# A change to a kernel

A Trainium2 kernel in raw Bass. Each change is traced through the code before it is run; then its result is given, and at the end why.

## The inputs

From the reference program:

~~~python
kernel_name = 'mk_adj_preln_d2_adj_r2_fd6dc4'
~~~

The reference program's inputs, by name, type and shape:

~~~text
x: float32 [8, 1024, 256]
adj: int32 [8, 1024, 1024]
L0_gnn_attn_w: float32 [3, 512]
L0_gnn_attn_b: float32 [3]
L0_gnn_W1: float32 [3, 256, 1024]
L0_gnn_b1: float32 [3, 1024]
L0_gnn_W2: float32 [3, 1024, 256]
L0_gnn_b2: float32 [3, 256]
L0_gnn_g1: float32 [3, 256]
L0_gnn_beta1: float32 [3, 256]
L0_gnn_g2: float32 [3, 256]
L0_gnn_beta2: float32 [3, 256]
L1_gnn_W: float32 [256, 256]
L1_gnn_a: float32 [512, 1]
~~~

## The kernel

This version passes the check below. Parts that the changes do not touch are left out, as marked.

~~~python
import math
from contextlib import ExitStack
import concourse.bass as bass
from concourse import mybir
P = 128
BATCH, N, D = 8, 1024, 256
LAYERS, FF = 3, 1024
NT = N // P
KD = D // P
FT = FF // P
HALF = N // 2
HT = NT // 2
EPS = 1e-5
SLOPE = 0.2
NOEDGE = -1e30
W_SCALE = 64.0
NF = 2 * FT
LAG = 2
GRING = 3
ORDER = [(0, 0), (1, 0), (0, 1), (1, 1), (0, 2), (2, 0), (0, 3), (1, 2), (2, 1), (3, 0), (1, 3), (2, 2),
         (3, 1), (4, 0), (2, 3), (3, 2), (4, 1), (5, 0), (3, 3), (4, 2), (5, 1), (6, 0), (4, 3), (5, 2),
         (7, 0), (6, 1), (5, 3), (7, 1), (6, 2), (7, 2), (6, 3), (7, 3)]
STEPS = len(ORDER)
STEP_OF = {gl: k for k, gl in enumerate(ORDER)}
RAW_AT = {0: 1, 3: 2, 7: 3, 11: 4, 15: 5, 19: 6, 23: 7}
GAT_AT = {5: 0, 8: 1, 12: 2, 16: 3, 20: 4, 24: 5, 29: 6, 30: 7}
LATE = {2, 3, 4, 29}
VERY_LATE = {1, 6, 24, 30, 31}
AHEAD = {11, 15, 19, 23, 27}
END = 24
def is_gat(k):
    return ORDER[k][1] == LAYERS
def ffn_index(k):
    return sum(not is_gat(i) for i in range(k))
def bank_uses(k):
    return sum(8 if is_gat(i) else 12 for i in range(k))
def variant(q):
    return "late" if q in LATE else "very late" if q in VERY_LATE else "ahead" if q in AHEAD else "early"
MAX_FE = {2: (0,), 3: (1,), 4: (2,), 5: (3,), 6: (4, 5), 7: (6, 7)}
MAX_FL = {7: (0, 1), 8: (2, 3), 9: (4, 5), 10: (6, 7)}
MAX_FV = {15: (0, 1), 16: (2, 3), 17: (4, 5), 18: (6, 7)}
MAX_GE = {2: (0, 1), 3: (2, 3), 4: (4, 5), 5: (6, 7)}
MAX_AHEAD = {22: (0, 1), 23: (2, 3), END: (4, 5, 6, 7)}
ALL8 = tuple(range(NT))
ALL16 = tuple(range(2 * NT))
UNITS_FE = {9: (0, 1), **{8 + u: (u,) for u in range(2, 16)}}
UNITS_FL = {12: (0, 1), 13: (2,), 14: (3,), 15: (4, 5), 16: (6,), 17: (7,), 18: (8, 9), 19: (10,),
            20: (11,), 21: (12, 13), 22: (14,), 23: (15,)}
UNITS_FV = {19: (0, 1), 20: (2, 3), 21: (4, 5), 22: (6, 7), 23: (8, 9), END: (10, 11, 12, 13, 14, 15)}
UNITS_FC = {9 + i: (2 * i, 2 * i + 1) for i in range(8)}
UNITS_GE = {6: (0, 1), 7: (2, 3), END: tuple(range(4, 16))}
UNITS_GA = {4: (0, 1), 5: (2, 3), 6: (4, 5), 7: (6, 7), END: tuple(range(8, 16))}
SHIFT_FE = {7: (0, 1, 2, 3), 11: (4,), 12: (5,), 13: (6,), 14: (7,)}
SHIFT_FL = {10: (0, 1), 11: (2, 3), 13: (4,), 14: (5,), 15: (6,), 16: (7,)}
SHIFT_FV = {18: (0, 1), 19: (2, 3), 20: (4, 5), 21: (6, 7)}
SHIFT_FC = {7: (0, 1, 2, 3), 9: (4, 5), 10: (6, 7)}
SHIFT_GE = {5: (0, 1, 2, 3), 7: (4, 5, 6, 7)}
SHIFT_GA = {0: (0, 1), 1: (2, 3), 2: (4, 5), 3: (6, 7)}
def prep_tables(k):
    q = k + 1
    if q >= STEPS:
        return dict(col=None, ct=None, s1=None, sj=None, row={}, units={}, shift={})
    v = variant(q)
    if v == "ahead":
        return dict(col=None, ct=None, s1=None, sj=None, row={}, units=UNITS_GA, shift=SHIFT_GA)
    if v == "early":
        if is_gat(k):
            return dict(col=None, ct=-1, s1=0, sj=1, row=MAX_GE, units=UNITS_GE, shift=SHIFT_GE)
        if q + 1 in AHEAD:
            return dict(col=None, ct=-1, s1=0, sj=1, row=MAX_FE, units=UNITS_FC, shift=SHIFT_FC)
        return dict(col=None, ct=-1, s1=0, sj=1, row=MAX_FE, units=UNITS_FE, shift=SHIFT_FE)
    if v == "late":
        return dict(col=3, ct=4, s1=5, sj=6, row=MAX_FL, units=UNITS_FL, shift=SHIFT_FL)
    if not is_gat(k):
        return dict(col=None, ct=12, s1=13, sj=14, row=MAX_FV, units=UNITS_FV, shift=SHIFT_FV)
    return dict(col=END, ct=END, s1=END, sj=END, row={END: ALL8}, units={END: ALL16}, shift={END: ALL8})
def build(nc, x, adj, attn_w, attn_b, W1, b1, W2, b2, g1, beta1, g2, beta2, gatW, gata, out):
    f32, f16, bf16, i32 = mybir.dt.float32, mybir.dt.float16, mybir.dt.bfloat16, mybir.dt.int32
    ALU, ACT = mybir.AluOpType, mybir.ActivationFunctionType
# ... lines 80 to 82 left out
    w_scratch = nc.dram_tensor("w_scratch", (LAYERS, P, 4 * 2048), f16).ap()
    ctx = ExitStack()
    with ctx:
        def sb(name, shape, dt=f32):
            return ctx.enter_context(nc.sbuf_tensor(name, shape, dt))
        def ps(name, shape, dt=f32):
            return ctx.enter_context(nc.psum_tensor(name, shape, dt))
        def sem(name):
            return ctx.enter_context(nc.semaphore(name))
# ... lines 92 to 94 left out
        xx = sb("xx", [P, 3, NT, D + 2])
        xc = sb("xc", [P, 2, NT, D])
        wb = sb("wb", [P, 4, 2048], f16)
        hT = sb("hT", [P, 2, KD, N], f16)
# ... lines 99 to 109 left out
        b2r = sb("b2r", [P, LAYERS, D], bf16)
# ... lines 111 to 120 left out
        sc = sb("sc", [P, 4, 2, NT])
        s1 = sb("s1", [P, NT])
        um = sb("um", [P, 2, NT])
        M = sb("M", [P, NT])
# ... lines 125 to 129 left out
        dgm = sb("dgm", [P, NT])
        csum = sb("csum", [P, D])
        junk = sb("junk", [P, 2, D], bf16)
        den = sb("den", [P, NT])
# ... lines 134 to 137 left out
        ve = sb("ve", [P, 4, NT])
        ng = sb("ng", [P, 4, NT])
        rs = sb("rs", [P, 4, NT])
        nb = sb("nb", [P, 4, NT])
        mjf = mj[:, :, :].rearrange("p a n -> p (a n)")
        xg = mjf[:, 0:4 * D].bitcast(f32).rearrange("p (a d) -> p a d", a=2)
        xgT = mjf[:, 4 * D:8 * D].bitcast(f16).rearrange("p (a k n) -> p a k n", a=2, k=KD)
        hTf = hT[:, :, :, :].rearrange("p a k n -> p (a k n)")
        v2, vn, va = (hTf[:, i * 4 * D:(i + 1) * 4 * D].bitcast(f32).rearrange("p (r d) -> p r d", r=2)
                      for i in range(3))
        nm2 = nm[:, 2, :, :].rearrange("p t n -> p (t n)")
        adjf = adjst[:, :, :].rearrange("p a n -> p (a n)").bitcast(f32)
        adj0 = pw[:, :, :].rearrange("p t n -> p (t n)").bitcast(i32).rearrange("p (t n) -> p t n", t=NT)
        def x1_of(g):
            if g < 6:
                return adjf.rearrange("p (t d) -> p t d", t=NT)
            return nm2[:, (g - 6) * 4096:(g - 5) * 4096].bitcast(f32).rearrange("p (t d) -> p t d", t=NT)
        OB = [ps(f"OB{i}", [P, 512]) for i in range(2)]
        FB = [ps(f"FB{i}", [P, 512]) for i in range(2)]
        RB = ps("RB", [P, N])
        TH = ps("TH", [P, KD, 2 * P])
        TP = ps("TP", [P, KD, 2 * P])
        THf = TH[:, :, :].rearrange("p a b -> p (a b)")
        TPf = TP[:, :, :].rearrange("p a b -> p (a b)")
        TPb = TPf.bitcast(bf16)
        const_ready = sem("const_ready")
        aw_ready = sem("aw_ready")
        raw_ready = sem("raw_ready")
        w0_ready = sem("w0_ready")
# ... lines 167 to 217 left out
        max_done = sem("max_done")
# ... lines 219 to 228 left out
        csc_done = sem("csc_done")
# ... lines 230 to 235 left out
        aff_done = [sem(f"aff_done{i}") for i in range(2)]
# ... lines 237 to 241 left out
        def layer(k):
            return ORDER[k][1]
        def weight_loads(k):
            ls = [layer(i) for i in range(k + 1) if not is_gat(i)]
            return sum(ls[i] != ls[i - 1] for i in range(1, len(ls)))
        def glo(n):
            return (glo_odd if n % 2 else glo_even), n // 2 + 1
        def second_done(n):
            if n % FT == FT - 1:
                return f2_done, 2 * (n // FT + 1)
            return s2_done, n + 1 - (n + 1) // FT
        def slot(k):
            return ORDER[k][0] % 3
        def fi(k):
            return ffn_index(k)
        def next_of(k):
            g, l = ORDER[k]
            return STEP_OF[(g, l + 1)] if l < 2 else None
        RAW_STEP = {g: STEP_OF[(g, 0)] for g in range(BATCH)}
        GAT_STEP = {g: STEP_OF[(g, 3)] for g in range(BATCH)}
        block = ctx.enter_context(nc.Block())
        @block.sync
        def _(sp):
            def load_x(g):
                if g > 0:
                    sp.wait_ge(nm_done, 8 * (g - 1) + 1)
                for h in range(2):
                    sp.dma_start(xx[:, g % 3, HT * h:HT * (h + 1), 0:D],
                                 x_v[g][:, HT * h:HT * (h + 1), :]).then_inc(x0_ready, 16)
            def load_adj(g, t):
                if 8 * (g - 1) + t >= 2:
                    sp.wait_ge(nm_done, 8 * g + t - 1)
                sp.dma_start(adjst[:, t % 2, :], adj_v[g][:, t, :]).then_inc(adj_ready[t % 2], 16)
            def load_adj0(i):
                sp.dma_start(adj0[:, 2 * i:2 * i + 2, :], adj_v[0][:, 2 * i:2 * i + 2, :]).then_inc(adj0_ready[i], 16)
            def load_gb(gb, g, beta, l, s):
                sp.dma_start(gb[:, 0, :], g[l].partition_broadcast(P)).then_inc(s, 16)
                sp.dma_start(gb[:, 1, :], beta[l].partition_broadcast(P)).then_inc(s, 16)
# ... lines 280 to 292 left out
            def store_piece(i):
                l, m = 1 + i // 2, i % 2
                sp.wait_ge(piece_lo, i + 1)
                sp.dma_start(w_scratch[l][:, m * 4096:(m + 1) * 4096], nm2[:, 4096:8192].bitcast(f16))\
                    .then_inc(w_stored, 16)
            def start():
# ... lines 299 to 306 left out
                for i in range(1, NT // 2):
                    load_adj0(i)
                raw0 = nm2.bitcast(f32)
                sp.dma_start(raw0[:, 0:2048].rearrange("p (k f) -> p k f", k=KD),
                             W1[0].rearrange("(k p) f -> p k f", p=P)).then_inc(w0_ready, 16)
                sp.dma_start(raw0[:, 2048:4096].rearrange("p (f d) -> p f d", f=FT),
                             W2[0].rearrange("(f p) d -> p f d", p=P)).then_inc(w0_ready, 16)
                st1 = xc[:, 1, :, :].rearrange("p t d -> p (t d)")
                sp.dma_start(st1[0:LAYERS * FT, 1920:2048], b1.rearrange("l (f p) -> (l f) p", p=P))\
                    .then_inc(raw_ready, 16)
# ... lines 317 to 321 left out
                load_gb(gb2, g2, beta2, 0, gb2_ready)
            def step(k):
                g, l = ORDER[k]
                if l < LAYERS and k > 0:
                    sp.wait_ge(aff_done[1], 8 * fi(k))
                    load_gb(gb2, g2, beta2, l, gb2_ready)
                if k in GAT_AT:
                    gg = GAT_AT[k]
                    if gg < 6:
                        sp.wait_ge(nm_done, 8 * (max(r for a, r in RAW_AT.items() if a < k) + 1))
                        if gg > 0:
                            sp.wait_ge(out_done, 128 * gg)
                    else:
                        sp.wait_ge(nms_done, 8 * (GAT_STEP[5] + 1))
                        sp.wait_ge(x1_done, 8 * gg)
                    if gg > 0:
                        sp.wait_ge(dg_step, 9 * gg)
                    sp.dma_start(dgi[:, :], adj[gg].rearrange("i j -> (i j)")[0:N * N:N + 1]
                                 .rearrange("(t p) -> p t", p=P), allow_slow_non_contiguous=True)\
                        .then_inc(dg_ready, 16)
                    sp.dma_start(x1_of(gg), x_v[gg]).then_inc(x1_ready, 16)
                if k in RAW_AT:
                    r = RAW_AT[k]
                    if r >= 3:
                        sp.wait_ge(agg_done, 8 * GAT_STEP[r - 3] + 8)
# ... lines 347 to 359 left out
                if l == LAYERS:
                    for t in range(NT):
                        sp.wait_ge(o_ready, 8 * g + t + 1)
                        sp.dma_start(out_v[g][:, t, :], x1_of(g)[:, t, :]).then_inc(out_done, 16)
                else:
                    later = [i for i in range(k + 1, STEPS) if not is_gat(i)]
                    if later:
                        ln = layer(later[0])
                        sp.wait_ge(aff_done[0], 8 * fi(k) + 8)
                        load_gb(gb1, g1, beta1, ln, gb1_ready)
                        if layer(k) != ln:
                            sp.wait_ge(w0_stored, 16)
                            if ln > 0 and later[0] == STEP_OF[(0, ln)]:
                                sp.wait_ge(w_stored, 32 * ln)
                            sp.wait_ge(f2_done, HT * fi(k) + HT)
                            sp.dma_start(wb[:, :, :].rearrange("p a b -> p (a b)"), w_scratch[ln])\
                                .then_inc(w_ready, 16)
# ... lines 377 to 381 left out
        def _(pool):
# ... lines 383 to 407 left out
            def ln_rstd(kind, i, j):
                n = 4 * i + j + 1
                c = slice(2 * j, 2 * j + 2)
                pool.wait_ge(st_done[kind], 8 * i + 2 * j + 2)
                pool.tensor_scalar(ve[:, kind, c], mv[:, kind, c, 1], 1.0, EPS,
                                   op0=ALU.mult, op1=ALU.add).then_inc(eps_done[kind], 1)
                pool.tensor_scalar(ng[:, kind, c], mv[:, kind, c, 0], -1.0, 0.0,
                                   op0=ALU.mult, op1=ALU.add).then_inc(eps_done[kind], 1)
                pool.wait_ge(eps_done[kind], 2 * n)
                pool.tensor_tensor(out=rs[:, kind, c], in0=ve[:, kind, c], in1=mhalf[:, :], op=ALU.pow)\
                    .then_inc(pow_done[kind], 1)
                pool.wait_ge(pow_done[kind], n)
                pool.tensor_tensor(out=nb[:, kind, c], in0=ng[:, kind, c], in1=rs[:, kind, c],
                                   op=ALU.mult).then_inc(nb_done[kind], 1)
            def affine(kind, k, t):
                gb, s = ((gb1, gb1_ready), (gb2, gb2_ready))[kind]
                v = xc[:, k % 2, t, :]
                o = (v, xx[:, slot(k), t, 0:D])[kind]
                n = 8 * fi(k) + t + 1
                if t == 0:
                    pool.wait_ge(s, 32 * (fi(k) + 1))
                pool.wait_ge(norm_done[kind], n)
                pool.tensor_tensor(out=v, in0=v, in1=gb[:, 0, :], op=ALU.mult).then_inc(mul_done[kind], 1)
                pool.wait_ge(mul_done[kind], n)
                pool.tensor_tensor(out=o, in0=v, in1=gb[:, 1, :], op=ALU.add).then_inc(aff_done[kind], 1)
            def self_edges(g, t):
                pool.wait_ge(nm_done, 8 * g + t + 1)
                d = nm[:, g % 3, t, t * P:(t + 1) * P]
                pool.tensor_tensor(out=d, in0=d, in1=notib[:, :], op=ALU.mult).then_inc(dfix_done, 1)
            def g_low(k, n):
                i = NF * fi(k) + n
                pool.wait_ge(ghi_done, i + 1)
                pool.tensor_tensor(out=gT[:, i % GRING, 1, :], in0=g32[:, :], in1=gT[:, i % GRING, 0, :],
                                   op=ALU.subtract).then_inc(glo_odd, 1)
            def x1_add(g, t):
                if t == 0:
                    pool.wait_ge(x1_ready, 16 * (g + 1))
                pool.wait_ge(aff_done[1], 8 * fi(STEP_OF[(g, 2)]) + t + 1)
                v = x1_of(g)[:, t, :]
                pool.tensor_tensor(out=v, in0=v, in1=xx[:, g % 3, t, 0:D], op=ALU.add).then_inc(x1_done, 1)
            def final(g, t):
                pool.wait_ge(elu_sum, 8 * g + t + 1)
                v = x1_of(g)[:, t, :]
                pool.tensor_tensor(out=v, in0=v, in1=va[:, t % 2, :], op=ALU.add).then_inc(o_ready, 1)
            def tail(k):
                ln_rstd(LN2, fi(k), 2)
                ln_rstd(LN2, fi(k), 3)
                for t in range(HT, NT):
                    affine(LN2, k, t)
            def ffn_step(k):
                i = fi(k)
                raw, gat = RAW_AT.get(k), GAT_AT.get(k)
                def x1_pair(j):
                    if gat is not None:
                        x1_add(gat, 2 * j)
                        x1_add(gat, 2 * j + 1)
                if k > 0 and not is_gat(k - 1):
                    tail(k - 1)
                if k + 1 in VERY_LATE and raw is not None:
                    for j in range(NT // 2):
# ... lines 468 to 473 left out
                        self_edges(raw, 2 * j + 1)
                elif k + 1 in VERY_LATE:
                    x1_pair(0)
                    x1_pair(1)
                    ln_rstd(LN1, i, 0)
                    affine(LN1, k, 0)
                    affine(LN1, k, 1)
                    x1_pair(2)
                    x1_pair(3)
                    ln_rstd(LNG, gat, 0)
                    ln_rstd(LN1, i, 1)
                    affine(LN1, k, 2)
                    affine(LN1, k, 3)
                    ln_rstd(LNG, gat, 1)
                    ln_rstd(LNG, gat, 2)
                    ln_rstd(LN1, i, 2)
                    affine(LN1, k, 4)
                    affine(LN1, k, 5)
                    ln_rstd(LNG, gat, 3)
                else:
                    for j in range(NT // 2 - 1):
                        ln_rstd(LN1, i, j)
                        affine(LN1, k, 2 * j)
                        affine(LN1, k, 2 * j + 1)
                        x1_pair(j)
                ln_rstd(LN1, i, 3)
                early = k + 1 not in VERY_LATE
                for n in range(NF):
                    if n % 2 == 1:
                        g_low(k, n)
                    if n == 1:
                        affine(LN1, k, 6)
                        affine(LN1, k, 7)
                        if early:
                            x1_pair(3)
                    if raw is not None and early:
                        if n in (1, 3, 5, 7):
                            ln_rstd(LNR, raw, n // 2)
                        if n in (3, 5, 7, 9):
                            self_edges(raw, n - 3)
                            self_edges(raw, n - 2)
                    if gat is not None and early and n in (1, 3, 5, 7):
                        ln_rstd(LNG, gat, n // 2)
                    if n == 11:
                        ln_rstd(LN2, i, 0)
                    if n == 13:
                        ln_rstd(LN2, i, 1)
# ... lines 521 to 524 left out
            def gat_step(k):
                g = ORDER[k][0]
                gat = GAT_AT.get(k)
                if not is_gat(k - 1):
                    tail(k - 1)
                if gat is not None:
# ... lines 531 to 538 left out
            def link(n, ins):
                ins.then_inc(b2_step, 1)
                pool.wait_ge(b2_step, n)
# ... lines 542 to 554 left out
            def gat_weight():
                gwf = hTf[:, 0:1024].bitcast(f32)
                gwh, gwl = (gw[:, i, :, :].rearrange("p k d -> p (k d)") for i in range(2))
                pool.tensor_scalar(gwf, gwf, W_SCALE, 0.0, op0=ALU.mult, op1=ALU.add).then_inc(gw_step, 1)
                pool.wait_ge(gw_step, 1)
                pool.tensor_copy(gwh, gwf).then_inc(gw_step, 1)
                pool.wait_ge(gw_step, 2)
                pool.tensor_tensor(out=gwl, in0=gwf, in1=gwh, op=ALU.subtract).then_inc(gw_step, 1)
# ... lines 563 to 576 left out
        def _(act):
# ... lines 578 to 591 left out
            def normalise_pair(kind, k, j):
                normalise(kind, k, 2 * j)
                normalise(kind, k, 2 * j + 1)
            def ht_high(k, j):
                act.wait_ge(ht_done, 4 * fi(k) + j + 1)
                if j == 0 and k == 0:
                    act.wait_ge(gw_step, 3)
                if j == 0 and k > 0 and is_gat(k - 1):
                    act.wait_ge(o_ready, 8 * (ORDER[k - 1][0] + 1))
                act.activation(hT[:, 0, :, 2 * P * j:2 * P * (j + 1)], TH[:, :, :], ACT.Copy)\
                   .then_inc(hth_done, 1)
# ... lines 603 to 619 left out
            def exps(q, u):
                h, jt = divmod(u, NT)
                act.wait_ge(x_done, 16 * q + u + 1)
                v = pw[:, jt, h * HALF:(h + 1) * HALF]
                act.activation(v, v, ACT.Exp, bias=sj2[:, q % 2, jt:jt + 1]).then_inc(exp_done, 1)
            def r2_copy(q):
                act.wait_ge(row1_done, q + 1)
                l = layer(q)
                if l < LAYERS:
                    act.activation(r2s[:, :], RB[:, :], ACT.Identity, bias=nab[:, l:l + 1],
                                   scale=-(1.0 - SLOPE)).then_inc(r2_done, 1)
                else:
                    act.activation(r2s[:, :], RB[:, :], ACT.Copy, scale=-(1.0 - SLOPE)).then_inc(r2_done, 1)
            def shifted_mask(q, it):
                act.wait_ge(cc_done, 2 * q + it // HT + 1)
                act.activation(nms[:, it, :], nm[:, slot(q), it, :], ACT.Identity, bias=cc[:, it:it + 1])\
                   .then_inc(nms_done, 1)
            def gat_pair(g, j):
                act.wait_ge(pt_done, 4 * g + j + 1)
                act.activation(xgT[:, 0, :, :], TP[:, :, :], ACT.Copy).then_inc(pth_done, 1)
            def gat_values(g, j):
                act.wait_ge(wh_done, 4 * g + j + 1)
                act.activation(xx[:, g % 3, 2 * j:2 * j + 2, 0:D], THf[:, :].rearrange("p (a d) -> p a d", a=2),
                               ACT.Copy, scale=1.0 / W_SCALE).then_inc(wv_done, 1)
            def elu(g, t):
                act.wait_ge(elu_min, 8 * g + t + 1)
                act.activation(vn[:, t % 2, :], vn[:, t % 2, :], ACT.Exp).then_inc(elu_exp, 1)
                act.activation(va[:, t % 2, :], v2[:, t % 2, :], ACT.Relu, scale=rden[:, t:t + 1])\
                   .then_inc(elu_max, 1)
            def piece_high(i):
                act.wait_ge(piece_ready, 16 * (i + 1))
                if i > 0:
                    act.wait_ge(w_stored, 16 * i)
                act.activation(nm2[:, 4096:6144].bitcast(f16), nm2[:, 0:4096].bitcast(f32), ACT.Copy,
                               scale=W_SCALE).then_inc(piece_hi, 1)
            def opening(k):
                tabs = prep_tables(k)
                low = k > 0 and not is_gat(k - 1)
                for u in range(NT, 2 * NT):
                    exps(k, u)
                    if u == NT + 2 and tabs["s1"] == 0:
                        r2_copy(k + 1)
                    if low and u in (NT + 2, NT + 3, NT + 4, NT + 5):
                        normalise(LN2, k - 1, u - (NT + 2) + HT)
            def shifts(k, at):
                for it in prep_tables(k)["shift"].get(at, ()):
                    shifted_mask(k + 1, it)
            def closing(k):
                if k + 1 < STEPS:
                    if prep_tables(k)["s1"] == END:
                        r2_copy(k + 1)
                    shifts(k, END)
                    for u in range(NT):
                        exps(k + 1, u)
            def ffn_step(k):
# ... lines 675 to 698 left out
                for n in range(NF):
# ... lines 700 to 718 left out
                    shifts(k, 8 + n)
                    if raw is not None and early and n in (2, 4, 6, 8):
                        normalise_pair(LNR, raw, n // 2 - 1)
                    if k + 2 in AHEAD and n == 12:
                        r2_copy(k + 2)
                    if gat is not None and early:
                        if n in (2, 4, 6, 8):
                            if n == 2:
                                act.wait_ge(max_done, 8 * (k + 1) + 8)
                            normalise_pair(LNG, gat, n // 2 - 1)
                        if n in (4, 6, 8, 10):
# ... lines 730 to 737 left out
            def gat_step(k):
                g = ORDER[k][0]
                tabs = prep_tables(k)
                gat = GAT_AT.get(k)
                opening(k)
                for t in range(NT):
                    elu(g, t)
                    if tabs["s1"] == t and t > 0:
                        r2_copy(k + 1)
                    shifts(k, t)
                    if gat is not None:
                        if t == 5:
                            act.wait_ge(max_done, 8 * k + 8)
                            normalise_pair(LNG, gat, 0)
                        if t == 6:
                            gat_pair(gat, 0)
                            normalise_pair(LNG, gat, 1)
                        if t == 7:
                            gat_values(gat, 0)
                            gat_pair(gat, 1)
                            normalise_pair(LNG, gat, 2)
                if gat is not None:
                    gat_values(gat, 1)
                    gat_pair(gat, 2)
                    normalise_pair(LNG, gat, 3)
# ... lines 763 to 769 left out
            for m in range(2):
                act.wait_ge(w0_ready, 32)
                act.activation(wb[:, 2 * m, :], nm2.bitcast(f32)[:, 2048 * m:2048 * (m + 1)], ACT.Copy,
                               scale=W_SCALE).then_inc(w0_hi, 1)
            for it in range(NT):
# ... lines 775 to 777 left out
            for k in range(STEPS):
                if is_gat(k):
                    gat_step(k)
                else:
                    ffn_step(k)
        @block.vector
        def _(dve):
            col_count = [0]
            def statistics(kind, i, tiles, src):
                for t in tiles:
                    if 8 * i + t >= 2:
                        dve.wait_ge(st_done[kind], 8 * i + t - 1)
                    dve.bn_stats(st[:, kind, t % 2, :], src[:, t, 0:D]).then_inc(bs_done[kind], 1)
                for t in tiles:
                    dve.wait_ge(bs_done[kind], 8 * i + t + 1)
                    dve.bn_aggr(mv[:, kind, t, :], st[:, kind, t % 2, :]).then_inc(st_done[kind], 1)
            def residual1(k, t):
# ... lines 795 to 799 left out
                if t == 0 and k >= 2:
                    dve.wait_ge(aff_done[1], 8 * (i - 1) if is_gat(k - 1) else 8 * max(i - 1, 0))
                dve.scalar_tensor_tensor(out=xc[:, k % 2, t, :], in0=o[:, 0:D], scalar=rden[:, t:t + 1],
                                         in1=xx[:, slot(k), t, 0:D], op0=ALU.mult, op1=ALU.add)\
# ... lines 804 to 806 left out
            def residual2(k, t):
                i = fi(k)
                dve.wait_ge(f2_done, HT * i + t // 2 + 1)
                dve.wait_ge(aff_done[0], 8 * i + t + 1)
                v = xc[:, k % 2, t, :]
                o = OB[(t % HT) // 2][:, (t % 2) * D:(t % 2 + 1) * D]
                ins = dve.scalar_tensor_tensor(out=v, in0=o, scalar=1.0 / W_SCALE, in1=v, op0=ALU.mult,
                                               op1=ALU.add)
                if t % 2 == 1:
                    ins.then_inc(ob_free, 1)
            def statistics2(k, j):
                dve.wait_ge(ob_free, bank_uses(k) + NT + j + 1)
                statistics(LN2, fi(k), (2 * j, 2 * j + 1), xc[:, k % 2, :, :])
            def scores(q, t):
                g, l = ORDER[q]
                src = xx[:, g % 3, t, 0:D]
                if l == 0:
                    dve.wait_ge(norm_done[LNR], 8 * g + t + 1)
                elif l == LAYERS:
                    dve.wait_ge(wv_done, 4 * g + t // 2 + 1)
                else:
                    dve.wait_ge(aff_done[1], 8 * fi(STEP_OF[(g, l - 1)]) + t + 1)
                n = scores_made[0]
                scores_made[0] += 1
                if n > 0:
                    dve.wait_ge(si_done, n)
                dve.tensor_tensor_reduce(out=junk[:, 0, :], in0=src, in1=aw[:, l, 0, :], scale=1.0,
                                         scalar=0.0, op0=ALU.mult, op1=ALU.add,
                                         accum_out=sc[:, q % 4, 1, t:t + 1]).then_inc(si_done, 1)
                if n > 0:
                    dve.wait_ge(sc_done, n)
                dve.tensor_tensor_reduce(out=junk[:, 1, :], in0=src, in1=aw[:, l, 1, :], scale=1.0,
                                         scalar=0.0, op0=ALU.mult, op1=ALU.add,
                                         accum_out=sc[:, q % 4, 0, t:t + 1]).then_inc(sc_done, 1)
            scores_made = [0]
            def col(ins):
                col_count[0] += 1
                ins.then_inc(col_step, 1)
                return col_count[0]
            def columns(q):
                v = sc[:, q % 4, :, :]
                dve.wait_ge(si_done, scores_made[0])
                dve.wait_ge(sc_done, scores_made[0])
                n = col(dve.tensor_copy(c3[:, :, 0, :], v))
                dve.wait_ge(col_step, n)
                n = col(dve.tensor_tensor(out=cr[:, :, :], in0=v, in1=c3[:, :, 0, :], op=ALU.subtract))
                dve.wait_ge(col_step, n)
                n = col(dve.tensor_copy(c3[:, :, 1, :], cr[:, :, :]))
                dve.wait_ge(col_step, n)
                dve.tensor_tensor(out=c3[:, :, 2, :], in0=cr[:, :, :], in1=c3[:, :, 1, :],
                                  op=ALU.subtract).then_inc(c3_done, 1)
            def cT_copy(q):
                dve.wait_ge(ct_done, q + 1)
                dve.tensor_copy(cT[:, :], TPb[0:64, 0:P]).then_inc(cT_done, 1)
            def constants(q):
                l = layer(q)
                dve.tensor_scalar(sj8[:, q % 2, :], sc[:, q % 4, 0, :], 1.0 - SLOPE, None, ALU.mult)
                dve.tensor_scalar(sj2[:, q % 2, :], sc[:, q % 4, 0, :], SLOPE, None, ALU.mult)
                if l < LAYERS:
                    ins = dve.tensor_scalar(s1[:, :], sc[:, q % 4, 1, :], ab[:, l:l + 1], None, ALU.add)
                else:
                    ins = dve.tensor_copy(s1[:, :], sc[:, q % 4, 1, :])
                dve.wait_ge(col_step, col(ins))
            def row_max(q, t):
                g, l = ORDER[q]
                if t == 0:
                    dve.wait_ge(rowj_done, q + 1)
                    if l == LAYERS:
                        dve.wait_ge(dg_step, 9 * g + 9)
                    if q - 1 in GAT_AT and is_gat(q - 1):
                        dve.wait_ge(wh_done, 4 * GAT_AT[q - 1] + 4)
                if l == 0:
                    dve.wait_ge(dfix_done, 8 * g + t + 1)
                n = 8 * q + t
                if n >= 2:
                    dve.wait_ge(max_done, n - 1)
                dve.tensor_tensor_reduce(out=mj[:, n % 2, :], in0=RB[:, :], in1=nm[:, g % 3, t, :],
                                         scale=1.0, scalar=-3e38, op0=ALU.add, op1=ALU.max,
                                         accum_out=M[:, t:t + 1]).then_inc(max_done, 1)
            def shift_columns(q, h):
                c = slice(HT * h, HT * (h + 1))
                dve.wait_ge(max_done, 8 * q + HT * (h + 1))
                if layer(q) == LAYERS:
                    dve.tensor_scalar(ef[:, ORDER[q][0] % 2, c], M[:, c], NOEDGE / 2, None, ALU.is_lt)
                n = col(dve.tensor_tensor(out=um[:, 0, c], in0=s1[:, c], in1=M[:, c], op=ALU.add))
                dve.wait_ge(col_step, n)
                n = col(dve.scalar_tensor_tensor(out=um[:, 1, c], in0=um[:, 0, c], scalar=SLOPE,
                                                 in1=um[:, 0, c], op0=ALU.mult, op1=ALU.max))
                dve.wait_ge(col_step, n)
                dve.tensor_tensor(out=cc[:, c], in0=s1[:, c], in1=um[:, 1, c], op=ALU.subtract)\
                   .then_inc(cc_done, 1)
            def score(q, u):
                h, jt = divmod(u, NT)
                half = slice(h * HALF, (h + 1) * HALF)
                dve.wait_ge(mt_done, 16 * q + u + 1)
                dve.scalar_tensor_tensor(out=pw[:, jt, half], in0=r2s[:, half],
                                         scalar=sj8[:, q % 2, jt:jt + 1],
                                         in1=RB[:, (u % 2) * HALF:(u % 2 + 1) * HALF],
                                         op0=ALU.max, op1=ALU.add).then_inc(x_done, 1)
            def ht_low(k, j):
                dve.wait_ge(hth_done, 4 * fi(k) + j + 1)
                cols = slice(2 * P * j, 2 * P * (j + 1))
                dve.tensor_tensor(out=hT[:, 1, :, cols], in0=TH[:, :, :], in1=hT[:, 0, :, cols],
                                  op=ALU.subtract).then_inc(htl_done, 1)
            def g_low(k, n):
                i = NF * fi(k) + n
                dve.wait_ge(ghi_done, i + 1)
                dve.tensor_tensor(out=gT[:, i % GRING, 1, :], in0=FB[i % 2][:, :], in1=gT[:, i % GRING, 0, :],
                                  op=ALU.subtract).then_inc(glo_even, 1)
            def edges(g, t):
                if g == 0:
                    dve.wait_ge(adj0_ready[t // 2], 16)
                    src = adj0[:, t, :]
                else:
                    dve.wait_ge(adj_ready[t % 2], 16 * (4 * (g - 1) + t // 2 + 1))
                    src = adjst[:, t % 2, :]
                dve.tensor_scalar(nm[:, g % 3, t, :], src, 0.0, NOEDGE, ALU.is_equal, ALU.mult)\
                   .then_inc(nm_done, 1)
            def raw_statistics(g, j):
                if j == 0:
                    dve.wait_ge(x0_ready, 32 * (g + 1))
                statistics(LNR, g, (2 * j, 2 * j + 1), xx[:, g % 3, :, :])
            def gat_statistics(g, j):
                dve.wait_ge(x1_done, 8 * g + 2 * j + 2)
                statistics(LNG, g, (2 * j, 2 * j + 1), x1_of(g))
            def gat_edges(g):
                dve.wait_ge(dg_ready, 16 * (g + 1))
                dve.tensor_scalar(dgm[:, :], dgi[:, :], 0.0, NOEDGE, ALU.is_equal, ALU.mult)\
                   .then_inc(dg_step, 1)
                dve.wait_ge(dg_step, 9 * g + 1)
                for t in range(NT):
                    d = nm[:, g % 3, t, t * P:(t + 1) * P]
                    dve.scalar_tensor_tensor(out=d, in0=ident[:, :], scalar=dgm[:, t:t + 1], in1=d,
                                             op0=ALU.mult, op1=ALU.add).then_inc(dg_step, 1)
            def gat_low(g, j):
                dve.wait_ge(pth_done, 4 * g + j + 1)
                dve.tensor_tensor(out=xgT[:, 1, :, :], in0=TP[:, :, :], in1=xgT[:, 0, :, :],
                                  op=ALU.subtract).then_inc(ptl_done, 1)
            def gat_sum(g):
                dve.wait_ge(cs_done, g + 1)
                dve.tensor_copy(csum[:, :], TPf[:, 0:D]).then_inc(csc_done, 1)
            def elu_a(k, t):
                g = ORDER[k][0]
                n = 8 * g + t + 1
                dve.wait_ge(agg_done, 8 * k + t + 1)
                if t == 0:
                    dve.wait_ge(csc_done, g + 1)
                o = OB[t % 2]
                if n > 2:
                    dve.wait_ge(o_ready, n - 2)
                e = ef[:, g % 2, t:t + 1]
                dve.scalar_tensor_tensor(out=den[:, t:t + 1], in0=e, scalar=float(N), in1=o[:, D:D + 1],
                                         op0=ALU.mult, op1=ALU.add).then_inc(den_done, 1)
                dve.scalar_tensor_tensor(out=v2[:, t % 2, :], in0=csum[:, :], scalar=e,
                                         in1=o[:, 0:D], op0=ALU.mult, op1=ALU.add)\
                   .then_inc(ob_free, 1)
                dve.wait_ge(den_done, n)
                dve.reciprocal(rden[:, t:t + 1], den[:, t:t + 1]).then_inc(rden_done, 1)
                dve.wait_ge(rden_done, 8 * k + t + 1)
                dve.wait_ge(ob_free, bank_uses(k) + t + 1)
                dve.tensor_scalar(vn[:, t % 2, :], v2[:, t % 2, :], rden[:, t:t + 1], 0.0, ALU.mult,
                                  ALU.min).then_inc(elu_min, 1)
            def elu_b(k, t):
                n = 8 * ORDER[k][0] + t + 1
                dve.wait_ge(elu_exp, n)
                dve.wait_ge(elu_max, n)
                dve.scalar_tensor_tensor(out=va[:, t % 2, :], in0=vn[:, t % 2, :], scalar=-1.0,
                                         in1=va[:, t % 2, :], op0=ALU.add, op1=ALU.add)\
                   .then_inc(elu_sum, 1)
            def piece_low(i):
                dve.wait_ge(piece_hi, i + 1)
                dve.scalar_tensor_tensor(out=nm2[:, 6144:8192].bitcast(f16), in0=nm2[:, 0:4096].bitcast(f32),
                                         scalar=W_SCALE, in1=nm2[:, 4096:6144].bitcast(f16), op0=ALU.mult,
                                         op1=ALU.subtract).then_inc(piece_lo, 1)
            def mask_rows(q, tiles):
                for t in tiles:
                    row_max(q, t)
                    if t % HT == HT - 1:
                        shift_columns(q, t // HT)
            def tile_scores(k, at):
                if k == 0 or is_gat(k - 1) or next_of(k - 1) is None:
                    return
                if k + 1 in LATE:
                    tiles = {2: (4, 5), 3: (6, 7)}.get(at, ())
                else:
                    tiles = {2: (4,), 3: (5,), 4: (6,), 5: (7,)}.get(at, ())
                for t in tiles:
                    scores(next_of(k - 1), t)
            def before(k):
                if prep_tables(k)["ct"] == -1:
                    cT_copy(k + 1)
                    constants(k + 1)
            def prepare(k, at):
                tabs = prep_tables(k)
                tile_scores(k, at)
                if tabs["col"] == at:
                    columns(k + 1)
                if tabs["ct"] == at:
                    cT_copy(k + 1)
                    constants(k + 1)
                mask_rows(k + 1, tabs["row"].get(at, ()))
            def early_columns(k):
                if k + 2 < STEPS and variant(k + 2) == "early":
                    columns(k + 2)
            def finish(k):
                tabs = prep_tables(k)
                q = k + 1
                if q >= STEPS:
                    return
                if tabs["col"] == END:
                    columns(q)
                    cT_copy(q)
                    constants(q)
                mask_rows(q, tabs["row"].get(END, ()))
                for u in tabs["units"].get(END, ()):
                    score(q, u)
            def unit_scores(k, at):
                for u in prep_tables(k)["units"].get(at - 1, ()):
                    score(k + 1, u)
            def ffn_step(k):
# ... lines 1027 to 1116 left out
                for t in range(HT, NT):
                    residual2(k, t)
                unit_scores(k, END)
                statistics2(k, 2)
                statistics2(k, 3)
                finish(k)
                if nxt is not None:
                    scores(nxt, 2)
                    scores(nxt, 3)
                if k + 2 in AHEAD:
                    mask_rows(k + 2, MAX_AHEAD[END])
            def gat_step(k):
                gat = GAT_AT.get(k)
                before(k)
                for t in range(NT):
# ... lines 1132 to 1137 left out
                        if t == 3:
                            gat_edges(gat)
                        if t >= 4:
                            gat_statistics(gat, t - 4)
                        if t >= 6:
                            gat_low(gat, t - 6)
                elu_b(k, NT - 1)
                for u in prep_tables(k)["units"].get(7, ()):
                    score(k + 1, u)
                if gat is not None:
                    gat_low(gat, 2)
                    gat_low(gat, 3)
                    for t in range(NT):
                        scores(GAT_STEP[gat], t)
                    gat_sum(gat)
                early_columns(k)
                finish(k)
            def w0_low(m):
                dve.wait_ge(w0_hi, m + 1)
                dve.scalar_tensor_tensor(out=wb[:, 2 * m + 1, :], in0=nm2.bitcast(f32)[:, 2048 * m:2048 * (m + 1)],
                                         scalar=W_SCALE, in1=wb[:, 2 * m, :], op0=ALU.mult,
                                         op1=ALU.subtract).then_inc(w0_lo, 1)
            dve.memset(c3[:, :, :, :], 0.0).then_inc(zero_done, 1)
            dve.memset(b2r[:, :, :], 0.0).then_inc(zero_done, 1)
            dve.wait_ge(zero_done, 2)
            for j in range(NT // 2):
                raw_statistics(0, j)
# ... lines 1165 to 1175 left out
            mask_rows(0, ALL8)
            for u in ALL16:
                score(0, u)
            dve.wait_ge(b1t_done, 1)
# ... lines 1180 to 1187 left out
        def _(pe):
            th_after, tp_after = [], []
            def mm(o, lhsT, rhs, first, last):
                return pe.matmul(o, lhsT, rhs, start=first, stop=last)
# ... lines 1192 to 1205 left out
            def transpose_h(k, j):
                pe.wait_ge(aff_done[0], 8 * fi(k) + 2 * j + 2)
                if th_after:
                    pe.wait_ge(*th_after[-1])
                for i in range(2):
                    for d in range(KD):
                        ins = pe.transpose(TH[:, d, i * P:(i + 1) * P],
                                           xc[:, k % 2, 2 * j + i, d * P:(d + 1) * P], ident[:, :])
                ins.then_inc(ht_done, 1)
                th_after.append((htl_done, 4 * fi(k) + j + 1))
            def hidden(k, n):
# ... lines 1217 to 1223 left out
                if f == 0:
                    pe.wait_ge(htl_done, 4 * fi(k) + 2 * h + 2)
                if i >= 2:
                    if i % 2 == 0:
# ... lines 1228 to 1263 left out
            def transpose_c(q):
                pe.wait_ge(c3_done, q + 1)
                if tp_after:
                    pe.wait_ge(*tp_after[-1])
                pe.transpose(TPb[0:64, 0:P], c3[:, :, :, :].rearrange("p v a t -> p (v a t)"),
                             identb[:, :]).then_inc(ct_done, 1)
                tp_after.append((cT_done, q + 1))
            def spread(v, done):
                for t in range(NT):
                    ins = mm(RB[:, t * P:(t + 1) * P], sel[32 * v:32 * v + 32, t, :],
                             cT[32 * v:32 * v + 32, :], True, True)
                ins.then_inc(done, 1)
            def spread_s1(q):
                pe.wait_ge(cT_done, q + 1)
                if q > 0:
                    pe.wait_ge(x_done, 16 * q)
                spread(1, row1_done)
            def spread_sj(q):
                pe.wait_ge(r2_done, q + 1)
                spread(0, rowj_done)
            def unit(q, u):
                h, jt = divmod(u, NT)
                if u == 0:
                    pe.wait_ge(max_done, 8 * q + 8)
                if u % NT == 0:
                    pe.wait_ge(nms_done, 8 * q + HT * (h + 1))
                if u >= 2:
                    pe.wait_ge(x_done, 16 * q + u - 1)
                for i in range(HT):
                    c = (u % 2) * HALF + i * P
                    ins = mm(RB[:, c:c + P], nms[:, HT * h + i, jt * P:(jt + 1) * P], identb[:, :], True, True)
                ins.then_inc(mt_done, 1)
            def gat_transpose(g, j):
                pe.wait_ge(norm_done[LNG], 8 * g + 2 * j + 2)
                pe.wait_ge(*tp_after[-1])
                for i in range(2):
                    for d in range(KD):
                        ins = pe.transpose(TP[:, d, i * P:(i + 1) * P], xg[:, i, d * P:(d + 1) * P],
                                           ident[:, :])
                ins.then_inc(pt_done, 1)
                tp_after.append((ptl_done, 4 * g + j + 1))
            def gat_product(g, j):
                pe.wait_ge(ptl_done, 4 * g + j + 1)
                pe.wait_ge(*th_after[-1])
                for i in range(2):
                    o = THf[:, i * D:(i + 1) * D]
                    rows = slice(i * P, (i + 1) * P)
                    for kd in range(KD):
                        mm(o, xgT[:, 0, kd, rows], gw[:, 0, kd, :], kd == 0, False)
                        mm(o, xgT[:, 0, kd, rows], gw[:, 1, kd, :], False, False)
                        ins = mm(o, xgT[:, 1, kd, rows], gw[:, 0, kd, :], False, kd == KD - 1)
                ins.then_inc(wh_done, 1)
                th_after.append((wv_done, 4 * g + j + 1))
            def gat_colsum(g):
                pe.wait_ge(wv_done, 4 * g + 4)
                pe.wait_ge(*tp_after[-1])
                for jt in range(NT):
                    ins = mm(TPf[:, 0:D], onesf[:, :], xx[:, g % 3, jt, 0:D], jt == 0, jt == NT - 1)
                ins.then_inc(cs_done, 1)
                tp_after.append((csc_done, g + 1))
            def prepare(k, at):
                tabs = prep_tables(k)
                if tabs["ct"] == at:
                    transpose_c(k + 1)
                if tabs["s1"] == at:
                    spread_s1(k + 1)
                if tabs["sj"] == at:
                    spread_sj(k + 1)
                for u in tabs["units"].get(at, ()):
                    unit(k + 1, u)
# ... lines 1334 to 1413 left out
_INS = ['x', 'adj', 'L0_gnn_attn_w', 'L0_gnn_attn_b', 'L0_gnn_W1', 'L0_gnn_b1', 'L0_gnn_W2',
        'L0_gnn_b2', 'L0_gnn_g1', 'L0_gnn_beta1', 'L0_gnn_g2', 'L0_gnn_beta2', 'L1_gnn_W', 'L1_gnn_a']
def kernel(**inputs):
# ... lines 1417 to 1422 left out
    for name in _INS:
        a = _np.ascontiguousarray(inputs[name])
        arrays[f"in_{name}"] = a
        args.append(nc.dram_tensor(f"in_{name}", a.shape, _mybir.dt.from_np(a.dtype),
                                   kind="ExternalInput").ap())
    out = nc.dram_tensor("out_x", (BATCH, N, D), _mybir.dt.float32, kind="ExternalOutput").ap()
# ... lines 1429 to 1432 left out
~~~

## The check

Each version is built for the chip and then run in the instruction-level simulator with its race detector on. The run must end, and the outputs must be finite and agree with the reference within bounds. A version can fail by a data race, a semaphore race, a deadlock, NaN or inf, wrong values, a read of memory that it has not written, or a refusal by the build. The simulator fills memory that was never written with NaN and refuses most reads of bytes that still belong to an earlier tile.

## Change 1, to the kernel above

~~~diff
--- before.py
+++ after.py
@@ -19,14 +19,14 @@
 GRING = 3
 ORDER = [(0, 0), (1, 0), (0, 1), (1, 1), (0, 2), (2, 0), (0, 3), (1, 2), (2, 1), (3, 0), (1, 3), (2, 2),
          (3, 1), (4, 0), (2, 3), (3, 2), (4, 1), (5, 0), (3, 3), (4, 2), (5, 1), (6, 0), (4, 3), (5, 2),
-         (7, 0), (6, 1), (5, 3), (7, 1), (6, 2), (7, 2), (6, 3), (7, 3)]
+         (7, 0), (6, 1), (7, 1), (6, 2), (7, 2), (5, 3), (6, 3), (7, 3)]
 STEPS = len(ORDER)
 STEP_OF = {gl: k for k, gl in enumerate(ORDER)}
 RAW_AT = {0: 1, 3: 2, 7: 3, 11: 4, 15: 5, 19: 6, 23: 7}
-GAT_AT = {5: 0, 8: 1, 12: 2, 16: 3, 20: 4, 24: 5, 29: 6, 30: 7}
-LATE = {2, 3, 4, 29}
-VERY_LATE = {1, 6, 24, 30, 31}
-AHEAD = {11, 15, 19, 23, 27}
+GAT_AT = {5: 0, 8: 1, 12: 2, 16: 3, 20: 4, 24: 5, 28: 6, 29: 7}
+LATE = {2, 3, 4, 26, 27, 28}
+VERY_LATE = {1, 6, 24}
+AHEAD = {11, 15, 19, 23}
 END = 24
 def is_gat(k):
     return ORDER[k][1] == LAYERS
@@ -48,6 +48,9 @@
             20: (11,), 21: (12, 13), 22: (14,), 23: (15,)}
 UNITS_FV = {19: (0, 1), 20: (2, 3), 21: (4, 5), 22: (6, 7), 23: (8, 9), END: (10, 11, 12, 13, 14, 15)}
 UNITS_FC = {9 + i: (2 * i, 2 * i + 1) for i in range(8)}
+MAX_GL = {4: (0, 1), 5: (2, 3), 6: (4, 5), 7: (6, 7)}
+UNITS_GL = {END: ALL16}
+SHIFT_GL = {6: (0, 1), 7: (2, 3), END: (4, 5, 6, 7)}
 UNITS_GE = {6: (0, 1), 7: (2, 3), END: tuple(range(4, 16))}
 UNITS_GA = {4: (0, 1), 5: (2, 3), 6: (4, 5), 7: (6, 7), END: tuple(range(8, 16))}
 SHIFT_FE = {7: (0, 1, 2, 3), 11: (4,), 12: (5,), 13: (6,), 14: (7,)}
@@ -64,6 +67,8 @@
     if v == "ahead":
         return dict(col=None, ct=None, s1=None, sj=None, row={}, units=UNITS_GA, shift=SHIFT_GA)
     if v == "early":
+        if is_gat(k - 1) and k - 1 in GAT_AT:
+            return dict(col=None, ct=1, s1=2, sj=3, row=MAX_GL, units=UNITS_GL, shift=SHIFT_GL)
         if is_gat(k):
             return dict(col=None, ct=-1, s1=0, sj=1, row=MAX_GE, units=UNITS_GE, shift=SHIFT_GE)
         if q + 1 in AHEAD:
@@ -147,11 +152,14 @@
                       for i in range(3))
         nm2 = nm[:, 2, :, :].rearrange("p t n -> p (t n)")
         adjf = adjst[:, :, :].rearrange("p a n -> p (a n)").bitcast(f32)
+        csum6 = b2r[:, :, :].rearrange("p l d -> p (l d)")[:, 0:2 * D].bitcast(f32)
         adj0 = pw[:, :, :].rearrange("p t n -> p (t n)").bitcast(i32).rearrange("p (t n) -> p t n", t=NT)
         def x1_of(g):
             if g < 6:
                 return adjf.rearrange("p (t d) -> p t d", t=NT)
-            return nm2[:, (g - 6) * 4096:(g - 5) * 4096].bitcast(f32).rearrange("p (t d) -> p t d", t=NT)
+            if g == 6:
+                return xc[:, 1, :, :]
+            return nm2[:, 0:4096].bitcast(f32).rearrange("p (t d) -> p t d", t=NT)
         OB = [ps(f"OB{i}", [P, 512]) for i in range(2)]
         FB = [ps(f"FB{i}", [P, 512]) for i in range(2)]
         RB = ps("RB", [P, N])
@@ -331,6 +339,8 @@
                         sp.wait_ge(nm_done, 8 * (max(r for a, r in RAW_AT.items() if a < k) + 1))
                         if gg > 0:
                             sp.wait_ge(out_done, 128 * gg)
+                    elif gg == 6:
+                        sp.wait_ge(aff_done[1], 8 * fi(k))
                     else:
                         sp.wait_ge(nms_done, 8 * (GAT_STEP[5] + 1))
                         sp.wait_ge(x1_done, 8 * gg)
@@ -495,7 +505,8 @@
                         ln_rstd(LN1, i, j)
                         affine(LN1, k, 2 * j)
                         affine(LN1, k, 2 * j + 1)
-                        x1_pair(j)
+                        if gat != 6 or j > 0:
+                            x1_pair(j - (gat == 6))
                 ln_rstd(LN1, i, 3)
                 early = k + 1 not in VERY_LATE
                 for n in range(NF):
@@ -505,6 +516,8 @@
                         affine(LN1, k, 6)
                         affine(LN1, k, 7)
                         if early:
+                            if gat == 6:
+                                x1_pair(2)
                             x1_pair(3)
                     if raw is not None and early:
                         if n in (1, 3, 5, 7):
@@ -747,7 +760,7 @@
                     shifts(k, t)
                     if gat is not None:
                         if t == 5:
-                            act.wait_ge(max_done, 8 * k + 8)
+                            act.wait_ge(max_done, 8 * k + (16 if variant(k + 1) == "early" else 8))
                             normalise_pair(LNG, gat, 0)
                         if t == 6:
                             gat_pair(gat, 0)
@@ -873,7 +886,7 @@
                     dve.wait_ge(rowj_done, q + 1)
                     if l == LAYERS:
                         dve.wait_ge(dg_step, 9 * g + 9)
-                    if q - 1 in GAT_AT and is_gat(q - 1):
+                    if q - 1 in GAT_AT and is_gat(q - 1) and variant(q) != "early":
                         dve.wait_ge(wh_done, 4 * GAT_AT[q - 1] + 4)
                 if l == 0:
                     dve.wait_ge(dfix_done, 8 * g + t + 1)
@@ -944,7 +957,7 @@
                                   op=ALU.subtract).then_inc(ptl_done, 1)
             def gat_sum(g):
                 dve.wait_ge(cs_done, g + 1)
-                dve.tensor_copy(csum[:, :], TPf[:, 0:D]).then_inc(csc_done, 1)
+                dve.tensor_copy(csum6 if g == 6 else csum[:, :], TPf[:, 0:D]).then_inc(csc_done, 1)
             def elu_a(k, t):
                 g = ORDER[k][0]
                 n = 8 * g + t + 1
@@ -957,7 +970,7 @@
                 e = ef[:, g % 2, t:t + 1]
                 dve.scalar_tensor_tensor(out=den[:, t:t + 1], in0=e, scalar=float(N), in1=o[:, D:D + 1],
                                          op0=ALU.mult, op1=ALU.add).then_inc(den_done, 1)
-                dve.scalar_tensor_tensor(out=v2[:, t % 2, :], in0=csum[:, :], scalar=e,
+                dve.scalar_tensor_tensor(out=v2[:, t % 2, :], in0=csum6 if g == 6 else csum[:, :], scalar=e,
                                          in1=o[:, 0:D], op0=ALU.mult, op1=ALU.add)\
                    .then_inc(ob_free, 1)
                 dve.wait_ge(den_done, n)
@@ -1147,9 +1160,12 @@
                 if gat is not None:
                     gat_low(gat, 2)
                     gat_low(gat, 3)
+                    gat_sum(gat)
+                    finish(k)
                     for t in range(NT):
                         scores(GAT_STEP[gat], t)
-                    gat_sum(gat)
+                    early_columns(k)
+                    return
                 early_columns(k)
                 finish(k)
             def w0_low(m):
~~~

### Trace

1. Diff in order.
 - ORDER: (5,3) moves from step 26 to 29. Tail is 24 (7,0), 25 (6,1), 26 (7,1), 27 (6,2), 28 (7,2), 29 (5,3), 30 (6,3), 31 (7,3).
 - GAT_AT, LATE, VERY_LATE, AHEAD: graph 6 is prepared at 28, graph 7 at 29; 26 to 28 are late; 25 and 29 to 31 are early.
 - MAX_GL, UNITS_GL, SHIFT_GL and a `prep_tables` branch with `ct=1, s1=2, sj=3`.
 - `csum6` lies over `b2r`; `x1_of(6)` over `xc[:, 1]`; `x1_of(7)` over the first half of `nm2`.
 - SP: graph 6 waits on `aff_done[1]`.
 - Pool: `x1_pair` is delayed one place for graph 6.
 - Act: `max_done` threshold 16 for an early successor.
 - DVE: `row_max` drops a `wh_done` wait; `csum6` in `gat_sum` and `elu_a`; the end of `gat_step` is reordered.

2. Which k takes the new branch? It needs k-1 to be a GAT step and in GAT_AT. The keys 5, 8, 12, 16, 20, 24, 28 are FFN steps; only 29 is GAT, so k=30 alone. k=0 makes `is_gat(-1)` true, but -1 is no key. k=29 has k-1=28, an FFN step, and takes the GE tables.

3. Does `sc[:, q % 4]` collide? Graph 5's scores now target q=29, slot 1, and are written in step 24, while q=25 also owns slot 1. `columns(25)` runs from `early_columns(23)`, and `constants(25)` from `before(24)`, as variant 25 is early. The gat scores of step 24 need statistics and products made inside that step, so they come later on the same queue; the exact lines are left out. q=30 uses slot 2 (last user 26), q=31 slot 3 (last user 27). No clash.

4. Order of `columns`: `transpose_c(q)` waits `c3_done` at q+1. Calls run 26, 27, 28 (late, at 3 in steps 25, 26, 27), then 29, 30, 31 from `early_columns(27)`, `(28)`, `(29)`. In step 27, `cT_copy(28)` at 4 waits `ct_done` before `columns(29)` overwrites `c3`, provided `early_columns` stands late in the unseen `ffn_step`. Tile scores for 26, 27 and 28 finish at index 3 before `columns`, since `prepare` calls `tile_scores` first.

5. Is `xc[:, 1]` free for graph 6? Step 27 uses parity 1 and step 28 parity 0. Of steps 0 to 27 five are GAT, so fi(28)=23 and SP waits `aff_done[1]` at 184, which includes all eight LN2 affines of step 27. Each increments on the add, the last reader of `v`. No FFN follows 28, so nobody rewrites the half before step 30 stores it. [P,8,256] fp32 is the shape of `x_v[g]`'s other destinations.

6. `x1_of(7)` covers 4096 bf16 words = 2048 fp32 of nm slot 2, which holds graph 5's mask for step 29. SP waits `nms_done` at 8*30=240: the eight shifted masks of step 29. Those follow `cc_done`, which follows every `row_max(29)`. The mask is dead by then.

7. `csum6`: 512 bf16 of `b2r` = 256 fp32, the rows of layers 0 and 1. Layer 1 is last needed at step 26; step 28 works on layer 2. `gat_sum(6)` waits `cs_done`, which PE raises after step 26's work; the Trainium skill states that matmuls start and complete in program order. Graph 5's `csum` survives `gat_sum(6)` in step 28. `gat_sum(7)` rewrites it after `elu_a(29, 7)`, which waits `ob_free` on the read. Step 30 reads `csum6`, step 31 `csum`. The exact slice read by `second` is left out.

8. Are the `mj` overlays ordered? `xg` and `xgT` share `mj` with `row_max`.
 - Step 28: Act waits `max_done` at 8*29+8=240 before LNG; MAX_FE ends at 7.
 - Step 29: `row_max(30)` runs at t=2 to 5. Its dropped `wh_done` would be graph 7's, not yet produced, so keeping it would stall. Graph 6's use ended before, since `gat_sum(6)` follows `cs_done`, then `wv_done`, then `wh_done`.
 - Act at t=5 waits 8*29+16=248, exactly all of `row_max(30)`, before writing `xg` for graph 7.
 - Step 30: `row_max(31)` has q-1=30, no key and no wait; but DVE passed `gat_sum(7)` in step 29, hence all products were done.

9. Can step 29 deadlock? Act at t=5 does `elu(5)`, shifts 0 to 3, then waits 248. DVE reaches `row_max` 6 and 7 at t=5, needing `rowj_done` and `dg_step` 63 (`gat_edges(6)`, step 28). Units 0, 1 at 6 need `nms_done` 244, given before Act's wait. Units 2, 3 at 7 need `x_done` 481 and 482, from scores DVE makes at 7 via `units.get(at - 1)`. DVE's t=6 `gat_low(7, 0)` comes earlier and needs PE's first gat transpose. If PE issued that only after `prepare(29, 7)`, a cycle would close; PE's `gat_step` is left out, so the suspicion stays open. Act's `gat_pair` at t=6 is compatible with the transpose being issued at 6.

10. End of step 29: DVE does `gat_low` 2 and 3, `gat_sum`, `finish`, then scores and columns(31). In the passing code `finish` held columns and `cT_copy` at END after `gat_sum`, so PE's colsum had to precede its END work. Units 4 to 15 now fit that same place. `gat_colsum` needs `wv_done`, not the scores, so moving scores later blocks nothing.

11. Step 30: `ct=1` needs `c3_done` 32, made at the end of step 29. `spread_s1(31)` waits `x_done` 496, so RB and `r2s` are free. Act runs `r2_copy(31)` at t=2, PE `sj` at 3, DVE rows at 4 to 7 with `dg_step` 72 from step 29's t=3. Shifts 0, 1 at 6 follow `cc_done` 63 from tile 3 at t=5; the last four are in `closing`. Units all lie at END on both engines.

12. Pool at step 28: j=1 gives pair 0, j=2 pair 1, n=1 pairs 2 and 3; four in all, before `ln_rstd(LNG, 6, 0)` at n=1. SP's load needs `tail(27)`, which pool runs first. DVE's statistics positions are left out; pair 3 was already at n=1, and LNG's `ln_rstd` begins there.

13. Remaining counters: FFN layers in the tail still run 0, 1, 1, 2, 2, so weight loads are unchanged. `residual1` waits 8*(i-1) on consecutive FFN steps, which covers step k-2. `ef` alternates 1, 0, 1. `adjst` is not reloaded after step 23's graph 7, so `x1_of(5)` lasts to step 29.

14. Weighing: no printed line breaks. The riskiest new access is graph 6's load into `xc[:, 1]`, closed by `sp.wait_ge(aff_done[1], 8 * fi(k))`. What is left is a possible cycle in the hidden PE order of step 29. The forecast is a pass.

Verdict before the run: it passes the check (chance of passing: 77 in 100).

### Result

The version passed the check. It also gave the right result on a Trainium2 chip.

## Why change 1 passed

A near version deadlocked:

~~~text
DeadlockException: Deadlock detected!
simulate(): machine quiescent with 59 timeline(s) still parked — deadlock:
  core 0 I-18843: parked on SemWait { wait: SyncWait { sync_type: semaphore, id: 135, ant_name: Some("wh_done"), wait_mode: sem_ge_imm, wait_value: Some(32), wait_reg: None }, receive_overhead_ns: 11 }
  core 0 I-34003: parked on SemWait { wait: SyncWait { sync_type: semaphore, id: 157, ant_name: Some("ob_free"), wait_mode: sem_ge_imm, wait_value: Some(332), wait_reg: None }, receive_overhead_ns: 29 }
[cut]
~~~

From that version to this one (the hunks that bear on the fault; 5 others are left out):

~~~diff
--- before.py
+++ after.py
@@ -148,4 +153,5 @@
         nm2 = nm[:, 2, :, :].rearrange("p t n -> p (t n)")
         adjf = adjst[:, :, :].rearrange("p a n -> p (a n)").bitcast(f32)
+        csum6 = b2r[:, :, :].rearrange("p l d -> p (l d)")[:, 0:2 * D].bitcast(f32)
         adj0 = pw[:, :, :].rearrange("p t n -> p (t n)").bitcast(i32).rearrange("p (t n) -> p t n", t=NT)
         def x1_of(g):
@@ -752,5 +761,5 @@
                     if gat is not None:
                         if t == 5:
-                            act.wait_ge(max_done, 8 * k + 8)
+                            act.wait_ge(max_done, 8 * k + (16 if variant(k + 1) == "early" else 8))
                             normalise_pair(LNG, gat, 0)
                         if t == 6:
@@ -878,5 +887,5 @@
                     if l == LAYERS:
                         dve.wait_ge(dg_step, 9 * g + 9)
-                    if q - 1 in GAT_AT and is_gat(q - 1):
+                    if q - 1 in GAT_AT and is_gat(q - 1) and variant(q) != "early":
                         dve.wait_ge(wh_done, 4 * GAT_AT[q - 1] + 4)
                 if l == 0:
@@ -949,5 +958,5 @@
             def gat_sum(g):
                 dve.wait_ge(cs_done, g + 1)
-                dve.tensor_copy(csum[:, :], TPf[:, 0:D]).then_inc(csc_done, 1)
+                dve.tensor_copy(csum6 if g == 6 else csum[:, :], TPf[:, 0:D]).then_inc(csc_done, 1)
             def elu_a(k, t):
                 g = ORDER[k][0]
@@ -962,5 +971,5 @@
                 dve.scalar_tensor_tensor(out=den[:, t:t + 1], in0=e, scalar=float(N), in1=o[:, D:D + 1],
                                          op0=ALU.mult, op1=ALU.add).then_inc(den_done, 1)
-                dve.scalar_tensor_tensor(out=v2[:, t % 2, :], in0=csum[:, :], scalar=e,
+                dve.scalar_tensor_tensor(out=v2[:, t % 2, :], in0=csum6 if g == 6 else csum[:, :], scalar=e,
                                          in1=o[:, 0:D], op0=ALU.mult, op1=ALU.add)\
                    .then_inc(ob_free, 1)
~~~

The easiest place to break was step 29, where graph 7 is prepared while `row_max(30)` runs. The code decides it: DVE must not wait for a product that depends on its own later instructions. `row_max` keeps `dve.wait_ge(wh_done, 4 * GAT_AT[q - 1] + 4)` only when `variant(q) != "early"`.

Without that test, q=30 gives 4*7+4 = 32, the value parked on `wh_done` in the near run. `MAX_GE` starts row maxima at 2, while graph 7's statistics begin at `t >= 4` on the same DVE queue, so its products could never arrive. The parked `ob_free` 332 is 328 uses before step 29 plus 4. It is likely PE waiting for a bank that the stuck DVE has not freed; the message does not name the engine.

Dropping the wait alone would expose the `mj` overlay: `xg` could be written while `row_max(30)` still uses `mj`. Act's threshold of 16 gives 8*29+16 = 248, all eight maxima of step 30, before graph 7's first normalise.

The near version also lacked `csum6`. There `gat_sum(6)` in step 28 would replace graph 5's `csum` before step 29 reads it, so rows whose `ef` is nonzero (no edge found) would get wrong values (not run). The passing version separates the two.

The trace in hindsight. The forecast was right. Step 8 decided it: it says the dropped `wh_done` "would be graph 7's, not yet produced, so keeping it would stall", which is what the near run shows, and it closes the overlay with 248. Step 7 covers the `csum` lifetime.

Step 14 ranked the `xc[:, 1]` load as riskiest, while the near run broke at the wait of step 8.

Step 9 left a possible cycle in PE's unseen `gat_step`; the finished runs settle that none closes. Steps 4, 7 and 12 rested partly on left-out lines: the place of `early_columns` in `ffn_step`, the `b2r` slice, and the statistics positions.

To carry over. When reordering steps makes a prepared graph's statistics follow the next step's row maxima on one in-order queue, check each wait there for a value that only later work on that queue can produce, and check that the other engine's threshold still guards the shared buffer.
